# A change to a kernel

A Trainium2 kernel in Tile for eight cores. Each change is traced through the code before it is run; then its result is given, and at the end why.

## The inputs

From the reference program:

~~~python
kernel_name = 'mk_prb_d1_jaxref_r8_314585'
~~~

The reference program's inputs, by name, type and shape, before any split over the cores:

~~~text
L0_attn_x: bfloat16 [4, 1024, 256]
L0_attn_W_kvd: bfloat16 [256, 64]
L0_attn_b_kvd: bfloat16 [64]
L0_attn_W_ku: bfloat16 [64, 2048]
L0_attn_b_ku: bfloat16 [2048]
L0_attn_W_vu: bfloat16 [64, 2048]
L0_attn_b_vu: bfloat16 [2048]
L0_attn_W_kr: bfloat16 [64, 1024]
L0_attn_b_kr: bfloat16 [1024]
L0_attn_W_qd: bfloat16 [256, 192]
L0_attn_b_qd: bfloat16 [192]
L0_attn_W_qu: bfloat16 [192, 2048]
L0_attn_b_qu: bfloat16 [2048]
L0_attn_W_qr: bfloat16 [192, 1024]
L0_attn_b_qr: bfloat16 [1024]
L0_attn_W_o: bfloat16 [2048, 256]
L0_attn_b_o: bfloat16 [256]
L0_ffn_weight: bfloat16 [256, 256]
L0_ffn_bias: bfloat16 [256]
~~~

## The kernel

This version passes the check below.

~~~python
import numpy as np
import concourse.bass as bass
import concourse.tile as tile
from concourse import mybir
F32 = mybir.dt.float32
F16 = mybir.dt.float16
BF = mybir.dt.bfloat16
I32 = mybir.dt.int32
ACT = mybir.ActivationFunctionType
ALU = mybir.AluOpType
AX = mybir.AxisListType
PSUM = bass.MemoryType.PSUM
ALL = [list(range(8))]
def input_shard_spec():
    hb = "hbm"
    return {
        "L0_attn_x": (("core_a", "core_b"), None, None),
        "L0_attn_W_ku": (None, hb),
        "L0_attn_b_ku": (hb,),
        "L0_attn_W_vu": (None, hb),
        "L0_attn_b_vu": (hb,),
        "L0_attn_W_kr": (None, hb),
        "L0_attn_b_kr": (hb,),
        "L0_attn_W_qu": (None, hb),
        "L0_attn_b_qu": (hb,),
        "L0_attn_W_qr": (None, hb),
        "L0_attn_b_qr": (hb,),
        "L0_attn_W_o": (hb, None),
    }
def _tables():
    inv = 1.0 / 10000.0 ** (np.arange(0, 64, 2) / 64.0)
    ang = inv[:, None] * np.arange(1024)[None, :]
    c, s = np.cos(ang), np.sin(ang)
    cos = np.concatenate([c, c, c, c], 0).astype(np.float16)
    sin = np.concatenate([-s, s, -s, s], 0).astype(np.float16)
    return np.stack([cos, sin], 1)
def kernel(tc, ins, outs):
    nc = tc.nc
    g = lambda n: ins["L0_attn_" + n]
    out = outs[0]
    sc = float(1.0 / np.sqrt(192.0))
    ET = mybir.EngineType
    tabs_d = nc.inline_tensor(_tables(), name="ropetab")
    perm_d = nc.inline_tensor(np.eye(128, dtype=np.float16)[np.arange(128) ^ 32], name="perm")
    with (
        tc.tile_pool(name="cst", bufs=1) as cst,
        tc.tile_pool(name="wrk", bufs=2) as wrk,
        tc.tile_pool(name="pp", bufs=3) as pp,
        tc.tile_pool(name="psS", bufs=1, space=PSUM) as psS,
    ):
        S_, A_, V_, G_, T_ = nc.sync, nc.scalar, nc.vector, nc.gpsimd, nc.tensor
        PS = psS.tile([128, 8, 512], F32, name="PS")
        SS = [PS[:, 2 * j:2 * j + 2, :].rearrange("p b k -> p (b k)") for j in range(2)]
        cz = PS[:, 7, :]
        ring = [0]
        def mb():
            ring[0] ^= 1
            return PS[:, 4 + ring[0], :]
        def v3(ap, k, dt=F32):
            return ap.bitcast(dt).rearrange("p (b k) -> p b k", k=k)
        def c4(n=4):
            return v3(cz[:, 0:65 * n], 65)
        xr = g("x")[0].rearrange("(t p) c -> p t c", p=128)
        xt = [cst.tile([128, 4, 256], BF, name=f"xt{h}") for h in range(2)]
        permt = cst.tile([128, 128], F16, name="permt")
        idt = cst.tile([128, 128], F16, name="idt")
        wcat = cst.tile([128, 2, 256], BF, name="wcat")
        wkv = cst.tile([128, 1024], BF, name="wkv")
        wqua = cst.tile([128, 1024], BF, name="wqua")
        wqub = cst.tile([64, 1024], BF, name="wqub")
        browz = cst.tile([2, 128], BF, name="browz")
        browa = cst.tile([8, 128], BF, name="browa")
        browb = cst.tile([16, 128], BF, name="browb")
        wq1 = cst.tile([128, 512], BF, name="wq1")
        wq2 = cst.tile([128, 512], BF, name="wq2")
        wkr = cst.tile([128, 512], BF, name="wkr")
        tabs = cst.tile([128, 2, 1024], F16, name="tabs")
        wo = cst.tile([128, 8, 256], BF, name="wo")
        wf = cst.tile([128, 2, 256], BF, name="wf")
        bo = cst.tile([128, 2, 256], BF, name="bo")
        row = lambda ap, p=128: ap.rearrange("(t p) -> t p", p=p)
        S_.dma_start(xt[0][:, 0:2, :], xr[:, 0:2, :])
        A_.dma_start(xt[0][:, 2:4, :], xr[:, 2:4, :])
        A_.dma_start(permt[:], perm_d[:, :])
        A_.preload_act_table_set("natural_log_exp_and_others")
        S_.dma_start(wqua[:], g("W_qu")[0:128, :])
        S_.dma_start(wkv[0:64, :], g("W_ku")[:, :])
        S_.dma_start(wkv[64:128, :], g("W_vu")[:, :])
        S_.dma_start(wcat[:, :, 0:192], g("W_qd").rearrange("(k p) c -> p k c", p=128))
        S_.dma_start(wcat[:, :, 192:256], g("W_kvd").rearrange("(k p) c -> p k c", p=128))
        S_.dma_start(wqub[:], g("W_qu")[128:192, :])
        V_.memset(idt[:].bitcast(F32), 0.0)
        warm = cst.tile([128, 512], F16, name="warm")
        V_.memset(warm[:].bitcast(F32), 0.0)
        for _ in range(8):
            T_.matmul(PS[:, 6, :], warm[:, 0:128], warm[:], start=True, stop=True)
        G_.affine_select(idt[:], idt[:], pattern=[[-1, 128]], compare_op=ALU.not_equal, fill=1.0, base=0,
                         channel_multiplier=1)
        G_.dma_start(browz[0:1, :], row(g("b_qd")[0:128]))
        G_.dma_start(browz[1:2, 0:64], row(g("b_qd")[128:192], 64))
        G_.dma_start(browz[1:2, 64:128], row(g("b_kvd"), 64))
        G_.dma_start(browa[4:8, :], row(g("b_kr")))
        G_.dma_start(browa[0:4, :], row(g("b_qr")))
        G_.dma_start(browb[0:8, :], row(g("b_qu")))
        G_.dma_start(browb[8:16, :], row(g("b_vu")))
        S_.dma_start(xt[1][:], xr[:, 4:8, :])
        S_.dma_start(wkr[64:128, :], g("W_kr")[:, :])
        S_.dma_start(wq1[:], g("W_qr")[0:128, :])
        S_.dma_start(wq2[0:64, :], g("W_qr")[128:192, :])
        S_.dma_start(tabs[:, :, 0:512], tabs_d[:, :, 0:512])
        S_.dma_start(tabs[:, :, 512:1024], tabs_d[:, :, 512:1024])
        id16, perm = idt[:], permt[:]
        idb = cst.tile([128, 128], BF, name="idb")
        cmask = cst.tile([128, 128], BF, name="cmask")
        mhalf = cst.tile([128, 4], F32, name="mhalf")
        a1 = cst.tile([128, 4, 2, 64], F16, name="a1")
        a2 = cst.tile([128, 4, 2, 64], F16, name="a2")
        xnT = [cst.tile([128, 2, 512], F16, name=f"xnT{h}") for h in range(2)]
        m0 = [cst.tile([128, 512], F16, name=f"m0_{h}") for h in range(2)]
        m1 = [cst.tile([128, 512], F16, name=f"m1_{h}") for h in range(2)]
        KQ = [cst.tile([128, 8, 2, 512], F16, name=f"KQ{h}") for h in range(2)]
        Vt = [cst.tile([128, 4, 65], F16, name=f"Vt{h}") for h in range(2)]
        bT = cst.tile([128, 8], F32, name="bT")
        bTz = cst.tile([128, 2], F32, name="bTz")
        bTh = cst.tile([128, 16], BF, name="bTh")
        bqr = cst.tile([128, 4], F32, name="bqr")
        wkvT = cst.tile([128, 8, 128], BF, name="wkvT")
        wquTa = cst.tile([128, 8, 128], BF, name="wquTa")
        wquTb = cst.tile([128, 8, 64], BF, name="wquTb")
        lb = cst.tile([128, 4], F32, name="lb")
        Mt = cst.tile([128, 4, 256], F16, name="Mt")
        bwT = cst.tile([128, 2, 256], F16, name="bwT")
        bsum = cst.tile([128, 256], F32, name="bsum")
        bias2 = cst.tile([128, 256], F32, name="bias2")
        xb = [cst.tile([128, 4, 256], F32, name=f"xb{h}") for h in range(2)]
        a1v = a1[:].rearrange("p t e k -> p t (e k)")
        a2v = a2[:].rearrange("p t e k -> p t (e k)")
        eps = cst.tile([128, 1], F32, name="eps")
        V_.memset(eps[:], 1e-5)
        V_.memset(mhalf[:], -0.5)
        V_.memset(wq2[64:128, :].bitcast(F32), 0.0)
        V_.memset(wkr[0:64, :].bitcast(F32), 0.0)
        V_.memset(a2[64:128].rearrange("p a b c -> p (a b c)").bitcast(F32), 0.0)
        V_.memset(cmask[:], 0.0)
        for h in range(2):
            V_.memset(Vt[h][:, :, 64:65], 1.0)
        class LN:
            def __init__(s, h):
                s.h = h
            def stats(s, lo, hi):
                if lo == 0:
                    s.st = wrk.tile([128, 4, 6], F32, name="st")
                for t in range(lo, hi):
                    V_.bn_stats(s.st[:, t, :], xt[s.h][:, t, :])
            def rstd(s):
                s.mv = wrk.tile([128, 4, 2], F32, name="mv")
                for t in range(4):
                    V_.bn_aggr(s.mv[:, t, :], s.st[:, t, :])
                ve = wrk.tile([128, 4], F32, name="ve")
                s.rs = wrk.tile([128, 4], F32, name="rs")
                if s.h == 0:
                    A_.activation(ve[:], s.mv[:, :, 1], ACT.Ln, bias=eps[:])
                    A_.activation(s.rs[:], ve[:], ACT.Exp, scale=-0.5)
                    return
                V_.tensor_scalar_add(ve[:], s.mv[:, :, 1], 1e-5)
                G_.tensor_tensor(s.rs[:], ve[:], mhalf[:], op=ALU.pow)
            def scale(s, eng, lo=0, hi=4):
                if lo == 0:
                    s.xn = wrk.tile([128, 4, 256], F16, name="xn")
                for t in range(lo, hi):
                    eng.tensor_scalar(s.xn[:, t, :], xt[s.h][:, t, :], s.mv[:, t, 0:1], s.rs[:, t:t + 1],
                                     op0=ALU.subtract, op1=ALU.mult)
            def tr0(s):
                for i in range(2):
                    px = v3(mb()[:, 0:256], 256, F16)
                    for t in range(2):
                        for k in range(2):
                            T_.transpose(px[:, k, t * 128:(t + 1) * 128],
                                         s.xn[:, 2 * i + t, k * 128:(k + 1) * 128], id16)
                    V_.tensor_copy(xnT[0][:, :, i * 256:(i + 1) * 256], px)
            def tr(s):
                px = v3(mb(), 512, F16)
                for t in range(4):
                    for k in range(2):
                        T_.transpose(px[:, k, t * 128:(t + 1) * 128], s.xn[:, t, k * 128:(k + 1) * 128], id16)
                V_.tensor_copy(xnT[s.h][:], px)
        def proj(h, m):
            pq = mb()
            for k in range(2):
                T_.matmul(pq, wcat[:, k, m * 128:(m + 1) * 128], xnT[h][:, k, :], start=(k == 0), stop=(k == 1))
            if m == 1:
                if h == 0:
                    V_.tensor_scalar_add(m1[h][:], pq, bTz[:, 1:2])
                else:
                    A_.activation(m1[h][:], pq, ACT.Identity, bias=bTz[:, 1:2])
                KTv = KQ[h][:, :, 0, :].rearrange("p (t e) s -> p t e s", e=2)
                src = m1[h][64:128, :].unsqueeze(1).broadcast_to([64, 4, 512])
                S_.dma_start(KTv[64:128, :, 0, :], src)
                S_.dma_start(KTv[0:64, :, 1, :], src)
            else:
                A_.activation(m0[h][:], pq, ACT.Identity, bias=bTz[:, 0:1])
        def ktd(h):
            KTv = KQ[h][:, :, 0, :].rearrange("p (t e) s -> p t e s", e=2)
            src = m1[h][64:128, :].unsqueeze(1).broadcast_to([64, 4, 512])
            S_.dma_start(KTv[64:128, :, 0, :], src)
            S_.dma_start(KTv[0:64, :, 1, :], src)
        def proj0():
            for m, dst, banks in ((1, m1[0], (6, 1)), (0, m0[0], (4, 5))):
                for i, b in enumerate(banks):
                    c = slice(i * 256, i * 256 + 256)
                    pq = PS[:, b, 0:256]
                    for k in range(2):
                        T_.matmul(pq, wcat[:, k, m * 128:(m + 1) * 128], xnT[0][:, k, c],
                                  start=(k == 0), stop=(k == 1))
                    if i == 0:
                        V_.tensor_scalar_add(dst[:, c], pq, bTz[:, m:m + 1])
                    else:
                        A_.activation(dst[:, c], pq, ACT.Identity, bias=bTz[:, m:m + 1])
                if m:
                    ktd(0)
        def vals(h, b):
            pv = v3(b[:, 0:256], 128, F16)
            for b in range(4):
                T_.transpose(pv[:, b, :], m1[h][:, b * 128:(b + 1) * 128], id16)
            V_.tensor_copy(Vt[h][:, :, 0:64], pv[:, :, 64:128])
        class Prep:
            def __init__(s, h, t):
                s.h, s.t = h, t
                s.cs = slice(t * 128, (t + 1) * 128)
                tb = tabs[:, :, h * 512:(h + 1) * 512].unsqueeze(2).broadcast_to([128, 2, 2, 512])
                s.cos, s.sin = tb[:, 0], tb[:, 1]
            def key(s):
                s.r = wrk.tile([128, 2, 512], F16, name="raw", bufs=4)
                p = mb()
                T_.matmul(p, wkr[:, s.cs], m1[s.h][:], start=True, stop=True)
                A_.activation(s.r[:, 0, :], p, ACT.Identity, bias=bT[:, 4 + s.t:5 + s.t])
            def qry(s, first=False, p=None, swap=True):
                p = mb() if p is None else p
                T_.matmul(p, wq1[:, s.cs], m0[s.h][:], start=True, stop=False)
                T_.matmul(p, wq2[:, s.cs], m1[s.h][:], start=False, stop=True)
                if first:
                    V_.tensor_scalar(s.r[:, 1, :], p, sc, bqr[:, s.t:s.t + 1], op0=ALU.mult, op1=ALU.add)
                else:
                    A_.activation(s.r[:, 1, :], p, ACT.Identity, bias=bqr[:, s.t:s.t + 1], scale=sc)
                s.w = wrk.tile([128, 2, 512], F16, name="sw", bufs=4)
                s.rc = wrk.tile([128, 2, 512], F16, name="rc", bufs=4)
                if not first:
                    G_.tensor_mul(s.rc[:], s.r[:], s.cos)
                if swap and not first:
                    for a, b in ((0, 32), (32, 0), (64, 96), (96, 64)):
                        S_.dma_start(s.w[a:a + 32], s.r[b:b + 32])
            def lat(s, direct, pl=None):
                pl = mb() if pl is None else pl
                T_.matmul(pl, a1v[:, s.t], m0[s.h][:], start=True, stop=False)
                T_.matmul(pl, a2v[:, s.t], m1[s.h][:], start=False, stop=True)
                o, e = KQ[s.h][0:64, 2 * s.t + 1, 1, :], KQ[s.h][64:128, 2 * s.t, 1, :]
                if direct:
                    A_.activation(e, pl[64:128], ACT.Identity, bias=lb[64:128, s.t:s.t + 1], scale=sc)
                    A_.activation(o, pl[0:64], ACT.Identity, bias=lb[0:64, s.t:s.t + 1], scale=sc)
                else:
                    tmp = wrk.tile([128, 512], F16, name="lat")
                    A_.activation(tmp[:], pl, ACT.Identity, bias=lb[:, s.t:s.t + 1], scale=sc)
                    S_.dma_start(o, tmp[0:64])
                    S_.dma_start(e, tmp[64:128])
            def fast(s):
                pw = SS[1].rearrange("p (j k) -> p j k", j=2)
                for j in range(2):
                    T_.matmul(pw[:, j, :], perm, s.r[:, j, :], start=True, stop=True)
                V_.tensor_mul(s.rc[:], s.r[:], s.cos)
                V_.tensor_scalar_mul(lb[:], cz[:, 16:20], sc)
                V_.tensor_mul(s.w[:], pw, s.sin)
            def swap(s, banks):
                for j, p in enumerate(banks):
                    T_.matmul(p, perm, s.r[:, j, :], start=True, stop=True)
                    V_.tensor_mul(s.w[:, j, :], p, s.sin[:, j, :])
            def rope(s, direct, eng, swe=None):
                (swe or eng).tensor_mul(s.w[:], s.w[:], s.sin)
                s.add(direct, eng)
            def add(s, direct, eng):
                e, o = KQ[s.h][0:64, 2 * s.t, :, :], KQ[s.h][64:128, 2 * s.t + 1, :, :]
                if direct:
                    V_.tensor_add(e, s.rc[0:64], s.w[0:64])
                    eng.tensor_add(o, s.rc[64:128], s.w[64:128])
                else:
                    ra = wrk.tile([128, 2, 512], F16, name="ra")
                    eng.tensor_add(ra[:], s.rc[:], s.w[:])
                    S_.dma_start(e, ra[0:64])
                    S_.dma_start(o, ra[64:128])
        def outw(j):
            pm = v3(mb(), 256)
            for h in range(4 * j, 4 * j + 4):
                t, e = h // 2 - 2 * j, h % 2
                T_.matmul(pm[e * 64:(e + 1) * 64, t, :], wkvT[:, h, 64:128], wo[:, h, :], start=True, stop=True)
            A_.copy(Mt[:, 2 * j:2 * j + 2, :], pm)
        ob = cst.tile([128, 2], F16, name="ob")
        def outb():
            pb = mb()[:, 0:2]
            for c in range(2):
                for h in range(8):
                    T_.matmul(pb[:, c:c + 1], wo[:, h, c * 128:(c + 1) * 128], bTh[:, 8 + h:9 + h],
                              start=(h == 0), stop=(h == 7))
            V_.tensor_copy(ob[:], pb)
        def outb2():
            pb = mb()[:, 0:256]
            for c in range(2):
                T_.matmul(pb[:, c * 128:(c + 1) * 128], ob[:, c:c + 1].broadcast_to([128, 128]), id16,
                          start=True, stop=True)
            V_.scalar_tensor_tensor(bias2[:], pb, 2.0, bsum[:], op0=ALU.mult, op1=ALU.add)
        def resid(h):
            G_.tensor_add(xb[h][:], xt[h][:], bias2[:].unsqueeze(1).broadcast_to([128, 4, 256]))
        bwn = cst.tile([128, 2, 256], F16, name="bwn")
        def ffnw():
            al = cst.tile([128, 2], F32, name="al")
            V_.tensor_reduce(al[:], wf[:], axis=AX.X, op=ALU.add, apply_absolute_value=True)
            V_.tensor_scalar_mul(al[:], al[:], 1.0 / 512.0)
            G_.tensor_scalar(bwn[:], wf[:], 0.0, 2.0, op0=ALU.is_ge, op1=ALU.mult)
            for t in range(2):
                G_.tensor_scalar(bwn[:, t, :], bwn[:, t, :], 1.0, al[:, t:t + 1], op0=ALU.subtract, op1=ALU.mult)
        def ffnt():
            p = v3(mb()[:, 0:256], 256, F16)
            for k in range(2):
                for t in range(2):
                    T_.transpose(p[:, k, t * 128:(t + 1) * 128], bwn[:, t, k * 128:(k + 1) * 128], id16)
            V_.tensor_copy(bwT[:], p)
        every = [cst.tile([128, 8, 256], BF, name=f"ev{i}") for i in range(8)]
        mine = [cst.tile([128, 256], BF, name=f"mi{i}") for i in range(8)]
        cn = [cst.tile([128, 8, 64], F16, name=f"cn{i}") for i in range(8)]
        units = []
        class Unit:
            def __init__(s, *parts):
                s.parts, s.nh, s.n, o = [], 0, 0, 0
                for i, heads in parts:
                    heads = list(heads)
                    nk = 128 * (i + 1)
                    st = 512 if i == 2 else nk
                    s.parts.append((i, heads, o, st, nk, s.nh, s.n))
                    o += st * len(heads)
                    s.nh += len(heads)
                    s.n += (i + 1) * len(heads)
                s.i, s.heads = s.parts[0][0], s.parts[0][1]
            def score(s, i, h, dst, lo, hi):
                hf, ii = i // 4, i % 4
                q = KQ[hf][:, h, 1, ii * 128:(ii + 1) * 128]
                cuts = [lo] + [c for c in (512,) if lo < c < hi] + [hi]
                for a, b in zip(cuts, cuts[1:]):
                    diag = b == 128 * (i + 1)
                    T_.matmul(dst[:, a - lo:b - lo], q, KQ[a // 512][:, h, 0, a % 512:a % 512 + b - a],
                              start=True, stop=not diag)
                    if diag:
                        T_.matmul(dst[:, b - lo - 128:b - lo], idb[:], cmask[:], start=False, stop=True)
            def scores(s):
                s.S = SS[s.b]
                for i, heads, o, st, nk, e0, b0 in s.parts:
                    for h in heads:
                        s.score(i, h, s.S[:, o:o + nk], 0, nk)
                        o += st
            def half(s, j):
                w, b = s.n * 64, s.bk[j]
                j = sorted(s.bk).index(b)
                s.score(s.i, s.heads[0], PS[:, b, 0:w], j * w, j * w + w)
            def whole(s):
                a, b = sorted(s.bk)
                if b == a + 1:
                    return [PS[:, a:b + 1, 0:s.n * 64]]
                return [PS[:, j:j + 1, 0:s.n * 64] for j in (a, b)]
            def rowmax(s):
                s.nm = wrk.tile([128, 8], F32, name="nm", bufs=4)
                if s.bk:
                    w = s.whole()
                    for j, v in enumerate(w):
                        V_.tensor_reduce(s.nm[:, j:j + 1], v, axis=AX.XY, op=ALU.max, negate=True)
                    if len(w) > 1:
                        V_.tensor_tensor(s.nm[:, 0:1], s.nm[:, 0:1], s.nm[:, 1:2], op=ALU.min)
                    return
                for i, heads, o, st, nk, e0, b0 in s.parts:
                    n = len(heads)
                    v = s.S[:, o:o + n * st].rearrange("p (e k) -> p e k", k=st)[:, :, 0:nk]
                    V_.tensor_reduce(s.nm[:, e0:e0 + n], v, axis=AX.X, op=ALU.max, negate=True)
            def exp(s):
                s.P = pp.tile([128, 8, 128], F16, name="P")
                if s.bk:
                    w = s.whole()
                    P = s.P[:, 0:s.n, :].rearrange("p b k -> p (b k)").rearrange("p (v j k) -> p v j k", v=len(w),
                                                                                 k=s.n * 64)
                    for j, v in enumerate(w):
                        A_.activation(P[:, j], v, ACT.Exp, bias=s.nm[:, 0:1])
                    return
                for i, heads, o, st, nk, e0, b0 in s.parts:
                    for e in range(len(heads)):
                        A_.activation(s.P[:, b0:b0 + i + 1, :].rearrange("p b k -> p (b k)"), s.S[:, o:o + nk],
                                      ACT.Exp, bias=s.nm[:, e0 + e:e0 + e + 1])
                        o, b0 = o + st, b0 + i + 1
            def tr(s, split, tiles):
                tiles = [t() for t in tiles]
                m = (s.n + (s is units[-1])) // 2 if split else 5 * s.n // 8
                s.Tp = [(tiles[0], 0, m), (tiles[-1], m, s.n)]
                for Tp, lo, hi in s.Tp:
                    for b in range(lo, hi):
                        T_.transpose(Tp[:, b, :], s.P[:, b, :], id16)
            def copy(s):
                s.PT = pp.tile([128, 8, 128], F16, name="PT")
                for (Tp, lo, hi), f in zip(s.Tp, (V_.tensor_copy, A_.copy)):
                    f(s.PT[:, lo:hi, :], Tp[:, lo:hi, :])
            def pv(s, ctx, c0):
                for i, heads, o, st, nk, e0, b0 in s.parts:
                    for e in range(len(heads)):
                        for b in range(i + 1):
                            T_.matmul(ctx[:, c0, :], s.PT[:, b0 + b, :], Vt[b // 4][:, b % 4, :],
                                      start=(b == 0), stop=(b == i))
                        c0, b0 = c0 + 1, b0 + i + 1
        def norm(ctx, dsts):
            lo, hi = dsts[0][0], dsts[-1][1]
            rl = wrk.tile([128, 4], F32, name="rl", bufs=4)
            V_.reciprocal(rl[:, lo:hi], ctx[:, lo:hi, 64])
            def mul():
                for a, b, dst in dsts:
                    V_.tensor_mul(dst, ctx[:, a:b, 0:64],
                                  rl[:, a:b].unsqueeze(2).broadcast_to([128, b - a, 64]))
            return mul
        class Out:
            def __init__(s, cc, i):
                s.cc, s.i, s.hf, s.ii = cc, i, i // 4, i % 4
            po = cz[:, 256:512]
            def ffn(s):
                for k in range(2):
                    T_.matmul(s.po, xnT[s.hf][:, k, s.ii * 128:(s.ii + 1) * 128], bwT[:, k, :],
                              start=(k == 0), stop=False)
            def tr(s, lo=0, hi=4, tile=None):
                s.pt = tile() if tile else v3(s.po, 128, F16)
                cnf = cn[s.i][:].rearrange("p h k -> p (h k)")
                for t in range(lo, hi):
                    T_.transpose(s.pt[:, t, :], cnf[:, t * 128:(t + 1) * 128], id16)
            def evac(s, lo=0, hi=4, eng=None):
                if lo == 0:
                    s.cT = wrk.tile([128, 4, 128], F16, name="cT")
                (eng or A_.copy)(s.cT[:, lo:hi, :], s.pt[:, lo:hi, :])
            def mm(s, lo=0, hi=4):
                for t in range(lo, hi):
                    T_.matmul(s.po, s.cT[:, t, :], Mt[:, t, :], start=False, stop=(t == 3))
            def send(s):
                i, cc = s.i, s.cc
                V_.scalar_tensor_tensor(mine[i][:], xb[s.hf][:, s.ii, :], 0.5, s.po, op0=ALU.mult, op1=ALU.add)
                cc.remote_dma_broadcast_einops(every[i][:], mine[i][:], remote_sem=cc.sems[i],
                                               repeat="R p f -> S p R f")
            def fin(s, last=False):
                i, cc = s.i, s.cc
                cc.wait_inc(cc.sems[i], 16, acquire=[every[i][:]])
                o = wrk.tile([128, 4, 256], BF, name="o")
                ev = every[i][:].rearrange("p (b e) c -> p b e c", e=2)
                dst = out[:, i * 128:(i + 1) * 128, :].rearrange("b p c -> p b c")
                for eng, q, lo, hi in ((V_, S_, 0, 2), (V_, A_, 2, 4)) if last else ((G_, S_, 0, 4),):
                    eng.tensor_add(o[:, lo:hi], ev[:, lo:hi, 0, :], ev[:, lo:hi, 1, :])
                    q.dma_start(dst[:, lo:hi], o[:, lo:hi])
        def body(cc):
            L0, L1 = LN(0), LN(1)
            V_.tensor_copy(idb[:], id16)
            L0.stats(0, 4)
            L0.rstd()
            G_.affine_select(cmask[:], cmask[:], pattern=[[-1, 128]], compare_op=ALU.is_ge,
                             fill=-1.0e9, base=0, channel_multiplier=1)
            G_.dma_start(wo[:], g("W_o").rearrange("(h d) c -> d h c", d=128))
            G_.dma_start(wf[:], ins["L0_ffn_weight"].rearrange("(t p) c -> p t c", p=128))
            G_.dma_start(bo[:, 0, :], g("b_o")[:].partition_broadcast(128))
            G_.dma_start(bo[:, 1, :], ins["L0_ffn_bias"][:].partition_broadcast(128))
            G_.tensor_add(bsum[:], bo[:, 0, :], bo[:, 1, :])
            def wtr(src, dst, n, b, copy):
                p = PS[:, b, :].bitcast(BF)[:, 0:8 * n].rearrange("p (h k) -> p h k", k=n)
                for h in range(8):
                    T_.transpose(p[:, h, :], src[:, h * 128:(h + 1) * 128], idb[0:n, 0:n])
                copy(dst[:], p)
            def btr(src, n, dst):
                p = cz[:, 0:n // 2].bitcast(BF)
                T_.transpose(p, src[:], idb[0:n, 0:n])
                V_.tensor_copy(dst[:], p)
            L0.scale(V_)
            wtr(wqua, wquTa, 128, 0, A_.copy)
            wtr(wkv, wkvT, 128, 2, A_.copy)
            L0.tr0()
            btr(browz, 2, bTz)
            proj0()
            btr(browa, 8, bT)
            V_.tensor_scalar_mul(bqr[:], bT[:, 0:4], sc)
            btr(browb, 16, bTh)
            wtr(wqub, wquTb, 64, 3, V_.tensor_copy)
            pr = {(h, t): Prep(h, t) for h in range(2) for t in range(4)}
            q, q2 = pr[0, 0], pr[0, 1]
            L1.stats(0, 2)
            q.key()
            q.qry(first=True)
            pa = SS[0].rearrange("p (j t e k) -> p j t e k", j=2, t=4, e=2)
            pl = cz[:, 16:20]
            for h in range(8):
                T_.matmul(pa[:, 0, h // 2, 1 - h % 2, :], wquTa[:, h, :], wkvT[:, h, 0:64], start=True, stop=True)
            for h in range(8):
                T_.matmul(pa[0:64, 1, h // 2, 1 - h % 2, :], wquTb[:, h, :], wkvT[:, h, 0:64], start=True, stop=True)
            for h in range(8):
                e = 1 - h % 2
                T_.matmul(pl[e * 64:(e + 1) * 64, h // 2:h // 2 + 1], wkvT[:, h, 0:64], bTh[:, h:h + 1],
                          start=True, stop=True)
            A_.copy(a1[:], pa[:, 0])
            A_.copy(a2[0:64], pa[0:64, 1])
            q.fast()
            q.lat(True)
            q2.key()
            q2.qry(p=cz, swap=False)
            q2.lat(False, PS[:, 6, :])
            q.add(True, V_)
            for t in range(4):
                hs = [2 * t, 2 * t + 1]
                units[len(units):] = [Unit((3, hs)), Unit((2, hs)), Unit((1, hs), (0, hs))]
            n1 = len(units)
            K0 = n1 + 2
            order = (5, 6, 7, 4)
            for i, hs in ((5, (0, 1, 2, 3)), (6, (0, 1, 2, 3)), (5, (4, 5, 6, 7)), (6, (4, 5, 6, 7)),
                          (7, range(8)), (4, range(8))):
                units[len(units):] = [Unit((i, [h])) for h in hs]
            N = len(units)
            for k in range(N):
                units[k].b, j = k % 2, 2 * (k - K0)
                units[k].bk = (j % 5, (j + 1) % 5) if k >= K0 + 2 else None
            done = {i: max(k for k in range(N) if units[k].i == i) for i in order}
            nop = lambda: (lambda: None)
            xy, zz, pe, md = [], {}, {}, {}
            K = lambda h, t: (lambda: pr[h, t].key())
            Q = lambda h, t: (lambda: pr[h, t].qry())
            L = lambda h, t: (lambda: pr[h, t].lat(False))
            R = lambda h, t, d, e: (lambda: pr[h, t].rope(d, e))
            P = lambda h, t: [K(h, t), Q(h, t), L(h, t)]
            early = {0: [L(0, 2), K(0, 3)], 1: [Q(0, 3), L(0, 3)]}
            xy += [lambda: outw(0), lambda: outw(1), lambda: proj(1, 1), lambda: proj(1, 0), K(1, 0), Q(1, 0), L(1, 0)]
            xy += [lambda: vals(1, mb())] + P(1, 1) + P(1, 2) + P(1, 3) + [outb2, ffnt]
            zz = {0: [lambda: pr[0, 1].add(True, V_), lambda: vals(0, cz)],
                  2: [R(0, 2, False, V_), L1.tr], 3: [ffnw],
                   11: [R(1, 2, False, G_)], 12: [R(1, 3, False, G_)],
                  10: [lambda: resid(0)], 18: [lambda: resid(1)]}
            zz.setdefault(9, []).append(outb)
            yy = {8: [R(1, 0, False, V_)], 9: [R(1, 1, False, V_)],3: [lambda: pr[0, 3].rope(False, G_, V_)]}
            outs_ = {i: Out(cc, i) for i in range(8)}
            def at(n, f):
                zz.setdefault(n, []).append(f)
            for j, i in enumerate((3, 2, 1, 5, 6, 0, 7)):
                o, e = outs_[i], n1 + 1 + 4 * j
                at(e, o.tr)
                at(e, o.evac)
                at(e + 1, o.ffn)
                at(e + 1, o.mm)
                md[e + 2] = o.send
                at(e + 4, lambda o=o: o.fin())
            o = outs_[order[-1]]
            TB = [lambda b=b: v3(PS[:, b, :], 128, F16) for b in range(8)]
            x, y = units[N - 2].bk
            fb, = set(range(5)) - set(units[N - 2].bk) - set(units[N - 1].bk)
            def part():
                o.po = PS[:, fb, 256:512]
                o.ffn()
                o.mm(0, 2)
            at(N - 3, lambda: o.tr(0, 2, TB[fb]))
            at(N - 3, lambda: o.evac(0, 2))
            def finish(k):
                u = units[k]
                if k < n1:
                    ctx = c4()
                    u.pv(ctx, 0)
                    return lambda: norm(ctx, [(e0, e0 + len(hs), cn[i][:, hs[0]:hs[0] + len(hs), :])
                                              for i, hs, o, st, nk, e0, b0 in u.parts])
                h, ctx = u.heads[0], c4()
                if k == N - 1:
                    ctx = v3(PS[:, 6, 0:260], 65)
                u.pv(ctx, h % 4)
                lo, hi = {N - 3: (0, 2), N - 2: (2, 3), N - 1: (3, 4)}.get(k, (0, 4 if h % 4 == 3 else 0))
                if hi:
                    return lambda: norm(ctx, [(lo, hi, cn[u.i][:, h // 4 * 4 + lo:h // 4 * 4 + hi, :])])
                return lambda: (lambda: None)
            pr[0, 2].key()
            units[0].scores()
            L1.stats(2, 4)
            units[0].rowmax()
            pr[0, 2].qry()
            units[1].scores()
            units[1].rowmax()
            q2.swap([PS[:, 6, :], cz])
            units[0].exp()
            for k in range(K0):
                units[k + 1].exp()
                for f in early.get(k, []):
                    f()
                units[k].tr(False, TB[6:7])
                units[k + 2].scores()
                units[k].copy()
                for f in yy.get(k, []):
                    f()
                units[k + 2].rowmax()
                if k == 0:
                    L1.rstd()
                    L1.scale(G_)
                if xy and k > 1:
                    xy.pop(0)()
                if xy and k > 1:
                    xy.pop(0)()
                fin1 = finish(k - 1) if k else nop
                fin1()()
                for f in zz.get(k, []):
                    f()
            assert not xy
            units[K0 + 2].half(0)
            for k in range(K0, N - 1):
                units[k + 1].exp()
                if k in md:
                    md[k]()
                if k + 2 < N:
                    units[k + 2].half(1)
                    units[k + 2].rowmax()
                if k + 3 < N:
                    units[k + 3].half(0)
                units[k].tr(True, TB[5:7])
                nrm = finish(k - 1)
                units[k].copy()
                nrm()()
                for f in zz.get(k, []):
                    f()
            units[N - 1].tr(True, [TB[x], TB[5]])
            units[N - 1].copy()
            nrm = finish(N - 2)()
            o.tr(2, 3, TB[y])
            o.evac(2, 3)
            nrm()
            finish(N - 1)()()
            part()
            o.tr(3, 4, TB[y])
            o.evac(3, 4, V_.tensor_copy)
            o.mm(2, 4)
            o.send()
            o.fin(True)
        with tc.collective(replica_groups=ALL, shared_outs=[e[:] for e in every], sems=8) as cc:
            with tc.manual_schedule(engines={ET.PE, ET.Activation, ET.DVE, ET.Pool}):
                body(cc)
~~~

## The check

Each version is built for the chip and then run in the instruction-level simulator with its race detector on. The run must end, and the outputs must be finite and agree with the reference within bounds. A version can fail by a data race, a semaphore race, a deadlock, NaN or inf, wrong values, a read of memory that it has not written, or a refusal by the build. The simulator fills memory that was never written with NaN and refuses most reads of bytes that still belong to an earlier tile. Tile gives a tile its slot at its first write; tiles of one tag take their slots in the order in which the code first writes them, while other ready work may be reordered; a deadlock over slots is found when the kernel is built. The race detector takes semaphore waits and drains, with what follows from them, as order. Queue order serves between TensorE's matmuls and transposes, except in the row-tile case below; on another engine it does not order a compute instruction's write after an earlier compute instruction's read, whatever the distance. It also counts as data races, when nothing orders them, two engines on one PSUM bank and 32-partition quadrant, reads included; two matmuls from different row tiles of one tiling mode into one bank and quadrant; and two Pool instructions in which different Q7 cores both read or both write the same 16 partitions, the cores being counted from each operand's start partition. A wait on an engine's compute instruction covers its earlier compute instructions. Most reads of SBUF or PSUM bytes last written under another tensor's name are refused, padding included.

## Change 1, to the kernel above

~~~diff
--- before.py
+++ after.py
@@ -480,8 +480,8 @@
             proj0()
             btr(browa, 8, bT)
             V_.tensor_scalar_mul(bqr[:], bT[:, 0:4], sc)
+            wtr(wqub, wquTb, 64, 3, A_.copy)
             btr(browb, 16, bTh)
-            wtr(wqub, wquTb, 64, 3, V_.tensor_copy)
             pr = {(h, t): Prep(h, t) for h in range(2) for t in range(4)}
             q, q2 = pr[0, 0], pr[0, 1]
             L1.stats(0, 2)
@@ -493,13 +493,13 @@
                 T_.matmul(pa[:, 0, h // 2, 1 - h % 2, :], wquTa[:, h, :], wkvT[:, h, 0:64], start=True, stop=True)
             for h in range(8):
                 T_.matmul(pa[0:64, 1, h // 2, 1 - h % 2, :], wquTb[:, h, :], wkvT[:, h, 0:64], start=True, stop=True)
+            A_.copy(a1[:], pa[:, 0])
+            A_.copy(a2[0:64], pa[0:64, 1])
+            q.fast()
             for h in range(8):
                 e = 1 - h % 2
                 T_.matmul(pl[e * 64:(e + 1) * 64, h // 2:h // 2 + 1], wkvT[:, h, 0:64], bTh[:, h:h + 1],
                           start=True, stop=True)
-            A_.copy(a1[:], pa[:, 0])
-            A_.copy(a2[0:64], pa[0:64, 1])
-            q.fast()
             q.lat(True)
             q2.key()
             q2.qry(p=cz, swap=False)
~~~

### Trace

1. The diff, hunk by hunk.
 - Hunk 1: `wtr(wqub, wquTb, 64, 3, ...)` moves before `btr(browb, 16, bTh)`, and its evacuation changes from `V_.tensor_copy` to `A_.copy`. It touches PSUM bank 3, `wquTb`, `wqub`, and bank 7 (`cz`) through `btr`.
 - Hunk 2: the eight `pl` matmuls into `cz[:, 16:20]` (bank 7) move from before the copies of `a1`, `a2` and `q.fast()` to after `q.fast()`. It touches bank 7, banks 0-3, and `lb`.

2. Hunk 1, operands. `wtr` builds `p = PS[:, 3, :].bitcast(BF)[:, 0:512]`, viewed as [128, 8, 64]. The source `wqub` is [64, 1024]. Each transpose takes `src[:, h*128:(h+1)*128]`, [64, 128], and gives [128, 64]. `copy(dst[:], p)` writes `wquTb` [128, 8, 64] BF in SBUF from PSUM. ScalarE may read any dtype from PSUM, as the Trainium skill's PSUM page states, and `A_.copy` already has this form for `wquTa`. The operands are legal.

3. Hunk 1, bank 3. Does something else hold bank 3 then? `wtr(wkv, wkvT, 128, 2, A_.copy)` uses bank 2 only: 8*128 BF = 2048 bytes. `proj0` uses banks 6, 1, 4, 5. The next user of bank 3 is `q.fast()`, where `SS[1]` is banks 2 and 3, and the `pa[:, 1]` matmuls use bank 1. Tile tracks the read by ScalarE before that PE write, since `PS` is one tile with its accesses recorded. This closes.

4. Hunk 1, bank 7. `btr(browa, 8, bT)` transposes into `cz[:, 0:4]`, copies to `bT`; `btr(browb, 16, bTh)` transposes into `cz[:, 0:8]`. PE now does the `wqub` transposes between the two, and the second still waits for the DVE copy of the first. `bTh` is still traced before the `pl` matmuls that read `bTh[:, h:h + 1]`. This closes.

5. Hunk 2, who writes `pl` and who reads it. The writer is `T_.matmul(pl[e * 64:(e + 1) * 64, h // 2:h // 2 + 1], ...)`, with `pl = cz[:, 16:20]`. The reader stands inside `fast`: `V_.tensor_scalar_mul(lb[:], cz[:, 16:20], sc)`. In the changed version `q.fast()` is called before the loop, so the read is traced before the write.

6. Could another line write those columns earlier? `cz = PS[:, 7, :]`, columns 16:20 fp32, that is bytes 64-79 of bank 7. Earlier writes to bank 7:
 - `btr(browz, 2, bTz)`: `cz[:, 0:1]`, bytes 0-3.
 - `btr(browa, 8, bT)`: `cz[:, 0:4]`, bytes 0-15.
 - `btr(browb, 16, bTh)`: `cz[:, 0:8]`, bytes 0-31.

 The warm-up matmuls go to `PS[:, 6, :]`. `proj0` and `wtr` do not touch bank 7. `mb()` gives banks 4 and 5. `q.key()` and `q.qry(first=True)` use `mb()`. `vals(0, cz)` and `q2.qry(p=cz, swap=False)` come later. So bytes 64-79 have no writer before the read.

7. Does the scheduler restore the order? The body stands under `tc.manual_schedule` for PE, Activation, DVE and Pool, and dependencies come from trace order in any case: a read traced ahead of a write becomes a write-after-read edge, holding the matmuls until `lb` is read. The data flow is therefore fixed the wrong way: `lb` takes unwritten PSUM. The simulator fills that with NaN and the check lists a read of memory not written as a failure.

8. Would NaN be met first, or the read? `lb` feeds `lat` as `bias=lb[64:128, s.t:s.t + 1]`, so values would be NaN in KQ. The question is which is reported. The DVE instruction in `fast` reads `cz[:, 16:20]` before any use of `lb`. The check names the read of memory the kernel "has not written" as its own failure, and the DVE read is where it occurs; NaN spreading to `lat` comes after it. Should the simulator tolerate the read, NaN would be the report.

9. Remaining places. The `a1` and `a2` copies read banks 0 and 1, written by the two earlier loops, so their move ahead of the `pl` loop is sound. `fast` writes `pw` in banks 2-3 after the `wkvT` and `wquTb` evacuations. The late `pl` writes to bank 7 are followed by `q2.qry(p=cz, swap=False)`, with PE order between them. No further fault shows, and no wait cycle forms: the matmuls wait on DVE, which waits on nothing of theirs.

10. Forecast. The move of the `pl` loop below `q.fast()` is certain on every schedule: `lb` is read from bank 7 columns 16-19 that nothing has written. The failure should show as a read of never-written memory; NaN on the way is the close alternative.

Verdict before the run: it reads memory that it has not written, or goes out of bounds (chance of passing: 2 in 100).

### Result

The version read memory that it had not written, or went out of bounds.

~~~text
concourse.bass_interp.WorkerFailure: Worker process crashed during simulation: 1 (exit code 1), 2 (exit code 1), 3 (exit code 1), 4 (exit code 1), 5 (exit code 1), 6 (exit code 1), 7 (exit code 1), 8 (exit code 1)
Worker 1 raised RuntimeError: Attempt to read data for psum tensor PS_106 (id: 1) accessed memory that's uninitialized
(The other workers' errors are in this exception's `raised`, and on stderr.)
~~~

## Trying a fix

Steps 5 to 7 found this: the uninitialized bytes of psum tensor PS_106 are `cz[:, 16:20]`, read inside `q.fast()`. The repair must put the `lb` scaling between the moved `pl` loop and `q.lat(True)`; moving that line keeps both hunks, the late matmuls included.

~~~diff
--- before.py
+++ after.py
@@ -268,5 +268,4 @@
                     T_.matmul(pw[:, j, :], perm, s.r[:, j, :], start=True, stop=True)
                 V_.tensor_mul(s.rc[:], s.r[:], s.cos)
-                V_.tensor_scalar_mul(lb[:], cz[:, 16:20], sc)
                 V_.tensor_mul(s.w[:], pw, s.sin)
             def swap(s, banks):
@@ -501,4 +500,5 @@
                 T_.matmul(pl[e * 64:(e + 1) * 64, h // 2:h // 2 + 1], wkvT[:, h, 0:64], bTh[:, h:h + 1],
                           start=True, stop=True)
+            V_.tensor_scalar_mul(lb[:], pl, sc)
             q.lat(True)
             q2.key()
~~~

All eight `pl` matmuls now precede the scaling, so it reads four written columns on all 128 partitions, and `lat` reads `lb` afterwards. Bank 7 is next written by `q2.qry(p=cz, swap=False)`, which Tile holds for the DVE read. No buffer grows and `fast` has only this one caller. The ScalarE evacuation of bank 3 is the untried part that the first fault could hide; its dependencies look complete, so success is likely. Chance of passing: 93 in 100.

The patched version passed the check.

The run bears out that the `lb` line had to follow the `pl` loop; it must also stay ahead of `q.lat(True)`, which reads `lb`. The patched version was not run on a chip. The patch cures the fault and keeps both hunks, though neither was tested alone. It gives up the place of the `lb` scaling ahead of the `s.w` multiply in `fast`. Moving the `pl` loop to just before `q.fast()` should also mend it (not run), with less of the move kept.

## Why change 1 failed

The deciding rule comes from the check: most reads of memory never written are refused, this VectorE read of PSUM among them. Tile takes its dependencies from the order of the code, so it does not put a later producer first. Before the change, the loop's place ahead of `q.fast()` protected the scaling inside the helper.

The fault would be there on a chip too (not run): the Trainium skill's PSUM page says data persists from the previous kernel, so `lb` would hold scaled leftover values (zeros in the first kernel of a fresh process, which drops the bias), and `lat` adds them as bias to the latent query in `KQ` for every head of half 0 and half 1.

The trace in hindsight. Steps 5 and 6 decided it, and they hold; so does the count of the `btr` outputs in step 6.

Step 8's doubt between a refused read and spreading NaN is settled by the message: the read is refused. Step 7 leaned on Tile's trace order under `tc.manual_schedule`, which the failing run and the pass of the patched version agree with.

To carry over. When instructions that write a buffer are moved to after a helper call, open the helper and check whether any line in it reads or writes the same bytes, since the call's name need not show the access.
